# A change to a kernel

A Trainium2 kernel in raw Bass. Each change is traced through the code before it is run; then its result is given, and at the end why.

## The inputs

From the reference program:

~~~python
kernel_name = 'mk_sandwich_d1_jaxref_r4_80e32a'
_drawn_inputs = setup_inputs
def setup_inputs(seed: int=0):
    np.random.seed(seed)
    _w = jnp.asarray
    def _L0_attn_setup():
        import jax, jax.numpy as jnp
        import numpy as np
        EPS = 1e-06
        def _l2_norm(t):
            inv = 1.0 / jnp.linalg.norm(t, ord=2, axis=-2)
            return t * inv[:, None, :]
        key = jax.random.key(seed)
        ks = jax.random.split(key, 8)
        B, C, D = (16, 512, 256)
        s = 1.0 / np.sqrt(D)
        return {'x': jax.random.normal(ks[0], (B, C, D), dtype=jnp.float32), 'Wq': jax.random.normal(ks[1], (D, D), dtype=jnp.float32) * s, 'bq': jnp.zeros((D,), dtype=jnp.float32), 'Wk': jax.random.normal(ks[2], (D, D), dtype=jnp.float32) * s, 'bk': jnp.zeros((D,), dtype=jnp.float32), 'Wv': jax.random.normal(ks[3], (D, D), dtype=jnp.float32) * s, 'bv': jnp.zeros((D,), dtype=jnp.float32), 'gamma': jax.random.normal(ks[4], (1,), dtype=jnp.float32) * 0.1}
    _L0_attn_in = _L0_attn_setup()
    def _L0_ffn_setup():
        import jax, jax.numpy as jnp
        import numpy as np
        B, S, D, E, H, DO = (4, 512, 256, 8, 1024, 256)
        TOP_K = 2
        LN_EPS = 1e-05
        key = jax.random.key(seed)
        ks = jax.random.split(key, 9)
        s = 0.02
        return {'x': jax.random.normal(ks[0], (B, S, D), dtype=jnp.float32), 'W1': jax.random.normal(ks[1], (E, D, H), dtype=jnp.float32) * s, 'b1': jnp.zeros((E, H), dtype=jnp.float32), 'W2': jax.random.normal(ks[2], (E, H, DO), dtype=jnp.float32) * s, 'b2': jnp.zeros((E, DO), dtype=jnp.float32), 'gate_W': jax.random.normal(ks[3], (D, E), dtype=jnp.float32) * s, 'shared_W': jax.random.normal(ks[4], (D, DO), dtype=jnp.float32) * s, 'shared_b': jnp.zeros((DO,), dtype=jnp.float32), 'gamma': jnp.ones((DO,), dtype=jnp.float32), 'beta': jnp.zeros((DO,), dtype=jnp.float32)}
    _L0_ffn_in = _L0_ffn_setup()
    _d = {'L0_attn_x': _L0_attn_in['x'], 'L0_attn_Wq': _L0_attn_in['Wq'], 'L0_attn_bq': _L0_attn_in['bq'], 'L0_attn_Wk': _L0_attn_in['Wk'], 'L0_attn_bk': _L0_attn_in['bk'], 'L0_attn_Wv': _L0_attn_in['Wv'], 'L0_attn_bv': _L0_attn_in['bv'], 'L0_attn_gamma': _L0_attn_in['gamma'], 'L0_ffn_W1': _L0_ffn_in['W1'], 'L0_ffn_b1': _L0_ffn_in['b1'], 'L0_ffn_W2': _L0_ffn_in['W2'], 'L0_ffn_b2': _L0_ffn_in['b2'], 'L0_ffn_gate_W': _L0_ffn_in['gate_W'], 'L0_ffn_shared_W': _L0_ffn_in['shared_W'], 'L0_ffn_shared_b': _L0_ffn_in['shared_b'], 'L0_ffn_gamma': _L0_ffn_in['gamma'], 'L0_ffn_beta': _L0_ffn_in['beta']}
    _x0 = _d['L0_attn_x']
    _d['L0_attn_x'] = jax.random.normal(jax.random.fold_in(jax.random.key(seed), 1), (8, 512, 256), dtype=_x0.dtype)
    del _x0
    return _d
def setup_inputs(seed=0):
    import zlib
    import numpy as np
    out = dict(_drawn_inputs(seed))
    spreads = {'L0_attn_bq': (0.0, 2.0),
     'L0_attn_bk': (0.0, 2.0),
     'L0_attn_bv': (0.0, 2.0),
     'L0_ffn_b1': (0.0, 0.1),
     'L0_ffn_b2': (0.0, 0.1),
     'L0_ffn_shared_b': (0.0, 0.1),
     'L0_ffn_gamma': (1.0, 0.2),
     'L0_ffn_beta': (0.0, 0.1)}
    factors = {'L0_attn_Wq': 34.271, 'L0_attn_Wk': 33.859, 'L0_attn_Wv': 36.575}
    for name, (base, spread) in spreads.items():
        noise = np.random.default_rng([zlib.crc32(name.encode()), seed]).standard_normal(out[name].shape)
        drawn = base * np.exp(spread * noise) if base else spread * noise
        out[name] = jnp.asarray(drawn.astype(out[name].dtype))
    for name, factor in factors.items():
        out[name] = (out[name] * factor).astype(out[name].dtype)
    return out
~~~

## The kernel

This version passes the check below. Parts that the changes do not touch are left out, as marked.

~~~python
from contextlib import ExitStack
import concourse.bass as bass
from concourse import mybir
from concourse.alu_op_type import AluOpType as ALU
ACT = mybir.ActivationFunctionType
AX = mybir.AxisListType
F32 = mybir.dt.float32
F16 = mybir.dt.float16
I32 = mybir.dt.int32
P = 128
EPS_LN = 1e-5
EPS_TAILOR = 1e-6
SX = 2048.0
TOP = 32768.0
ROUTE = 496
PICKS, PLACES = 11, 14
KAPPA = 0.0625
NORMS, TAILOR = 3, 3
SETUP_V = 14
EV_BOUNDS, EV = 4, 9
EXP_MASK = 0x7F800000
EXP_FLIP = float(0x7F000000)
BT = 256
# ... lines 24 to 31 stand in the diff
    T = C // P
    NF = D // P
    NH = H // P
    TOK = B * C
    NG = TOK // P
    NB = 2 * TOK // BT + E - 1
    PAIRS = 2 * TOK
    RB = TOK // BT
    SLOTS = (E * RB + NB - 2 * TOK // BT) * BT
    PAD_COLS = SLOTS // P
    KEPT = 7
    LENT = 4
    EARLY = -(-(2 * C * FIRST - E * (BT - 1)) // BT)
    LATER = NB - EARLY
# ... lines 46 to 59 left out
    with ctx:
# ... lines 61 to 78 left out
        block_at = sb("block_at", [P, NB + 1], I32)
# ... lines 80 to 105 left out
        tab = sb("tab", [P, 3, E], F32)
        slot_i = sb("slot_i", [P, B, 2, T], I32)[:, :, :, :]
        pay = sb("pay", [P, B, T, 2, 4], I32)[:, :, :, :, :]
        ej_i = sb("ej_i", [P, NB + 1], I32)
        tb = sb("tb", [P, ROWS, HALVES, 4], I32)
# ... lines 111 to 176 left out
        both = routing_buf([P, T, E], F16)
# ... lines 178 to 188 left out
        block_no = routing_buf([P, NB], F32)
        over = routing_buf([P, NB], F32)
# ... lines 191 to 209 left out
        banks = ctx.enter_context(nc.psum_tensor("banks", [P, 8 * 512], F32))
        PS = [banks[:, i * 512:(i + 1) * 512] for i in range(8)]
        GRAM_PS, TURN_PS, SMALL_PS, COS_PS = PS[0], PS[1], PS[2], PS[5]
        AWQ_PS = PS[3].rearrange("p (f d) -> p f d", f=NF)
        AWK_PS = PS[4].rearrange("p (f d) -> p f d", f=NF)
        MIX_PS = banks[:, 3 * 512:5 * 512].rearrange("p (f n) -> p f n", f=NF)
        Z_PS = banks[:, 6 * 512:8 * 512].rearrange("p (t d) -> p t d", t=T)
        SHARED_PS = [PS[0], PS[1]]
        NORM_AT, SUM_AT, COUNT_AT, EXPERT_AT = 0, 2 * NF, 8, 8 + (T + 1) * E
# ... lines 219 to 225 left out
        rows_in = [sem(f"rows_in{k}") for k in range(ROWS)]
        y_stored = [sem(f"y_stored{k}") for k in range(2)]
        y_ps = sem("y_ps")
        tail_in = [sem(f"tail_in{b}") for b in range(B - 1)]
        u_in = sem("u_in")
        final_in = sem("final_in")
# ... lines 232 to 239 left out
        y_ready = sem("y_ready")
# ... lines 241 to 249 left out
        y_biased = sem("y_biased")
# ... lines 251 to 360 left out
        def settle(eng):
            eng.sem_inc(passed, 1)
# ... lines 363 to 370 left out
        def w1_part(e, k):
            return W[:, bass.ds(e * WE, 2 * NF * H)].rearrange("p (f k n) -> p f k n", f=NF, k=2)[:, :, k, :]
        def w2_part(e, k):
            return W[:, bass.ds(e * WE + 2 * NF * H, 2 * NH * D)].rearrange("p (j k n) -> p j k n", j=NH, k=2)[:, :, k, :]
# ... lines 375 to 377 left out
        xg = zf([P, 2 * HALVES, 2 * D], F16)
        xbT = zf([P, 2 * NF * 2, BT], F16)
        h32 = zf([P, 2, 2 * BT], F32)
        y32 = zf([P, 2 * HALVES, D], F32)
        hhl = stage[:, :].bitcast(F16).rearrange("p (q j k n) -> p q j k n", q=2, j=NH, k=2)
        b2e = zone[:, 0:E * D]
# ... lines 384 to 389 left out
        mvt = [paid[:, k * 2 * NG:(k + 1) * 2 * NG].rearrange("p (g c) -> p g c", c=2) for k in range(2)]
        sdt = [paid[:, (4 + k) * NG:(5 + k) * NG] for k in range(2)]
        cft = [paid[:, (6 + k) * NG:(7 + k) * NG] for k in range(2)]
        slots = slot_i.rearrange("p b k t -> p (b k t)").bitcast(F32)
        shift_i = slots[:, 0:NG]
        shift_o = slots[:, NG:2 * NG]
        LATE_PS = PS[7]
        def x_rows(b):
            return X[:, (b % RING) * T:(b % RING + 1) * T, :]
        def x_tile(b, t):
            return X[:, (b % RING) * T + t, :]
        def group_of(groups, tile):
            return [n for n, (lo, hi) in enumerate(groups) if lo <= tile < hi][0]
        def turned_bank(b, f):
# ... lines 404 to 409 stand in the diff
        xrows = x_in.rearrange("b (p t) d -> b p (t d)", t=T)
        outrows = out.rearrange("b (p t) d -> b p (t d)", t=T)
        xfv = xf_rows.rearrange("(b p t) d -> b p (t d)", p=P, t=T)
        uv = u_rows.rearrange("(b p t) d -> b p t d", p=P, t=T)
        LEAVE = (0, 1, 3, 2)
        def mm3(pe, o, lh, ll, rh, rl, first, last):
            pe.matmul(o, lh, rh, start=first, stop=False)
            pe.matmul(o, lh, rl, start=False, stop=False)
            return pe.matmul(o, ll, rh, start=False, stop=last)
        def tokens(b):
            return b if 0 <= b < B else None
        def expert(i):
            return i if 0 <= i < E else None
        def slot(i):
# ... lines 424 to 426 left out
        def _(sp):
# ... lines 428 to 495 left out
            tv = table.rearrange("(j h p) c -> j p h c", p=P, h=HALVES)
            def load_rows(j):
                at0 = sp.value_load(block_at[0:1, j:j + 1], min_val=0, max_val=SLOTS // BT - 1)
                if j >= ROWS:
                    sp.wait_ge(y_stored[j % 2], 16 * HALVES * ((j - ROWS) // 2 + 1))
                sp.dma_start(tb[:, j % ROWS, :, :], tv[bass.ds(at0, 1)].squeeze(0)).then_inc(rows_in[j % ROWS], 16)
# ... lines 502 to 511 left out
            for j in range(2, ROWS):
# ... lines 513 to 521 left out
            sp.dma_start(b2e, b2.rearrange("e d -> (e d)").partition_broadcast(P)).then_inc(b2_in, 16)
# ... lines 523 to 525 left out
            def fetch_u(b):
                sp.wait_ge(u_stored, 16 * B)
                sp.wait_ge(gap_ready, B)
                sp.wait_ge(x1_stored, 16 * B)
                sp.wait_ge(xf_ready, T * B)
                sp.wait_ge(u_in, 16 * b)
                if b >= RING + 2:
                    sp.wait_ge(blocks_ready, 3)
                sp.dma_start(ub[b].rearrange("p t d -> p (t d)"), ubv[b]).then_inc(u_in, 16)
            for j in range(ROWS, NB):
                if j == EARLY:
                    sp.wait_ge(blocks_ready, 2)
                    sp.wait_ge(table_rest, 16 * 2 * T * (B - FIRST))
                load_rows(j)
# ... lines 540 to 546 stand in the diff
            for k in range(2):
                sp.dma_start(last_y[k].rearrange("p t d -> p (t d)"), yv[k, B - 1]).then_inc(final_in, 16)
            for k in range(2):
                sp.wait_ge(final_sum, 5 + k)
                sp.dma_start(out[B - 1].rearrange("(p t) d -> p t d", t=T)[:, 2 * k:2 * k + 2, :],
                             ub[B - 1][:, 2 * k:2 * k + 2, :]).then_inc(stored, 16)
            sp.wait_ge(stored, 16 * 2)
            sp.wait_ge(out_added, 16 * (B - 1))
        @block.gpsimd
        def _(g):
            g.memset(eps[:, 0:1], EPS_LN / SX / SX).then_inc(consts_set, 1)
            g.memset(eps[:, 2:3], EPS_LN).then_inc(consts_set, 1)
            g.memset(eps[:, 1:2], 4 * EPS_LN).then_inc(consts_set, 1)
            g.memset(ident32, 0.0).then_inc(identity_set, 1)
# ... lines 561 to 586 left out
            g.iota(block_no, [[1, NB]], base=0, channel_multiplier=0, allow_small_or_imprecise_dtypes=True).then_inc(block_consts, 1)
# ... lines 588 to 597 left out
            def place(b):
# ... lines 599 to 602 left out
                settle(g)
                link = chain(g, placed, PLACES * b)
                link(g.tensor_tensor(rank, counts[:, 0:T * E].rearrange("p (t e) -> p t e", e=E), place_of.unsqueeze(1).broadcast_to([P, T, E]), ALU.add))
                link(g.tensor_tensor(place_of, place_of, counts[:, T * E:(T + 1) * E], ALU.add))
                for k in range(2):
                    link(g.tensor_tensor(by_expert, pick[b % 2][k], rank, ALU.mult))
                    over_experts(link, slot_f, by_expert, ALU.add)
                    settle(g)
                    link(g.tensor_copy(slot_i[:, b, k, :], slot_f))
                settle(g)
# ... lines 613 to 618 left out
            def write_slots(b, t):
                for k in range(2):
                    g.indirect_dma_start(out=table, out_offset=bass.IndirectOffsetOnAxis(ap=slot_i[:, b, k, t:t + 1], axis=0),
                                         in_=pay[:, b, t, k, :], in_offset=None).then_inc(table_first if b < FIRST else table_rest, 16)
            def gather(j):
                g.wait_ge(rows_in[j % ROWS], 16 * (j // ROWS + 1))
                if j == 0:
                    g.wait_ge(xf_stored, 16 * FIRST)
                if j == EARLY:
                    g.wait_ge(xf_stored, 16 * B)
                if j >= 2:
                    g.wait_ge(xb_turned, j - 1)
                settle(g)
                for h in range(HALVES):
# ... lines 633 to 641 stand in the diff
            for b in range(B - 2):
                place(b)
                if b >= FIRST - 1:
                    keep_places(b)
                g.wait_ge(placed, PLACES * (b + 1))
                settle(g)
                write_slots(b, 0)
                g.wait_ge(mix_ps, b + 3)
                if b + 3 == B:
                    gather(0)
                    gather(1)
                write_slots(b, 1)
                g.wait_ge(z_ps, b + 3)
                write_slots(b, 2)
# ... lines 656 to 661 left out
            def add_rows(b, k):
                if k == 0:
                    done = 4 * (b + 1) + E - 1
                    g.wait_ge(u_gelu, b + 1)
                    g.wait_ge(y_stored[0], 16 * HALVES * ((done + 1) // 2))
                    g.wait_ge(y_stored[1], 16 * HALVES * (done // 2))
                else:
                    g.wait_ge(tail_in[b], 16)
                g.dma_start(ub[b].rearrange("p t d -> p (t d)"), yv[k, b], accum_op=ALU.add).then_inc(tail_in[b], 16)
            def add_out(b):
                g.wait_ge(last_normed, T * (b + 1))
                g.wait_ge(x1_stored, 16 * B)
                g.dma_start(outrows[b], ub[b].rearrange("p t d -> p (t d)"), accum_op=ALU.add).then_inc(out_added, 16)
            for j in range(NB):
                scatter(j)
                if j + 4 < NB:
                    gather(j + 4)
                if j == 4 or j == 6:
                    place(B - 2 + (j - 4) // 2)
                    keep_places(B - 2 + (j - 4) // 2)
                    g.wait_ge(placed, PLACES * (B - 1 + (j - 4) // 2))
                    settle(g)
                if 4 <= j < 8:
                    write_slots(B - 2 + (j - 4) // 2, j % 2 * 2)
                    write_slots(B - 2 + (j - 4) // 2, j % 2 * 2 + 1)
                if j == 26:
                    for b in range(5):
                        add_rows(b, 0)
                if j == 27:
                    for b in range(5):
                        add_rows(b, 1)
                if j in (30, 34):
# ... lines 694 to 700 stand in the diff
            pe.wait_ge(identity_set, 2)
            pe.wait_ge(wqk_shifted, 1)
            for f in range(NF):
                for j in range(2 * NF):
                    mm = pe.transpose(MIX_PS[:, f, j * P:(j + 1) * P], wqk_n[:, j, f * P:(f + 1) * P], ident32)
            mm.then_inc(wqk_turned, 1)
            pe.wait_ge(consts_set, 6)
            def grams(b):
                pe.wait_ge(xs_ready, T * (b + 1))
                pe.wait_ge(gram_ready, b)
                pe.wait_ge(u_ready, past(T * (b - 2)))
                for i in range(NF):
                    for t in range(T):
                        mm = pe.matmul(GRAM_PS[:, i * D:(i + 1) * D], xs[:, t, i * P:(i + 1) * P], xs[:, t, :], start=(t == 0), stop=(t == T - 1))
                mm.then_inc(gram_ps, 1)
            def turn_x(b, f):
# ... lines 717 to 720 left out
                for t in range(T):
                    mm = pe.transpose(TURN_PS[:, t * P:(t + 1) * P], xs[:, t, f * P:(f + 1) * P], ident32)
                mm.then_inc(x_turned, 1)
            def weigh(b):
# ... lines 725 to 728 left out
                for k, (o, name) in enumerate(((AWQ_PS, awq_ps), (AWK_PS, awk_ps))):
                    for i in range(NF):
                        for l in range(NF):
                            mm = pe.matmul(o[:, i, :], gram[:, l, i * P:(i + 1) * P], wqkT[:, l, k * D:(k + 1) * D], start=(l == 0), stop=(l == NF - 1))
                    mm.then_inc(name, 1)
            def column_norms(b):
# ... lines 735 to 742 left out
                for c in range(NF):
                    for l in range(NF):
                        mm = pe.matmul(SMALL_PS[:, SUM_AT + c:SUM_AT + c + 1], uq[:, l, c * P:(c + 1) * P], ones32[:, 0:1], start=(l == 0), stop=(l == NF - 1))
                mm.then_inc(norms_ps, 1)
            def cosines(b):
                pe.wait_ge(uq_ready, b + 1)
                pe.wait_ge(mixT_ready, b)
                for l in range(NF):
                    for f in range(NF):
                        mm = pe.matmul(COS_PS[:, l * D:(l + 1) * D], wqkT[:, f, D + l * P:D + (l + 1) * P], uq[:, f, :], start=(f == 0), stop=(f == NF - 1))
                mm.then_inc(cosines_ps, 1)
            def mix(b):
                pe.wait_ge(cosines_ready, NF * (b + 1))
                pe.wait_ge(vsum_ready, 1)
                for n in range(NF):
                    for l in range(NF):
                        mm = pe.matmul(MIX_PS[:, n, 0:D + 1], gk[:, l, n * P:(n + 1) * P], wv1[:, l, 0:D + 1], start=(l == 0), stop=(l == NF - 1))
                mm.then_inc(mix_ps, 1)
            def turn_mix(b):
                pe.wait_ge(mix_scaled, NF * (b + 1))
                pe.wait_ge(mixT_ready, b)
                for f in range(NF):
                    for n in range(NF):
                        mm = pe.transpose(COS_PS[:, f * D + n * P:f * D + (n + 1) * P], ymix[:, n, f * P:(f + 1) * P], ident32)
                mm.then_inc(mix_turned, 1)
            def attend(b):
# ... lines 769 to 771 left out
                for t in range(T):
                    for f in range(NF):
                        mm = pe.matmul(Z_PS[:, t, :], xT[b % 2][:, f, t * P:(t + 1) * P], mixT[:, f, :], start=(f == 0), stop=(f == NF - 1))
                mm.then_inc(z_ps, 1)
            def turn_xf(b, f):
# ... lines 777 to 788 left out
                for t in range(T):
                    for k in range(2):
                        mm = pe.transpose(bank[:, (k * T + t) * P:(k * T + t + 1) * P], xfhl[:, t, k, f * P:(f + 1) * P], ident[:, :])
                mm.then_inc(xf_turned, 1)
            def shared(b, n):
# ... lines 794 to 802 left out
                for f in range(NF):
                    mm3(pe, o, xfT[:, f, 0, ts], xfT[:, f, 1, ts], sgs[:, f, 0, :], sgs[:, f, 1, :], f == 0, False)
                for k in range(2):
                    mm = pe.matmul(o, row2048, srow[:, k, :], start=False, stop=(k == 1))
                mm.then_inc(shared_ps, 1)
# ... lines 808 to 813 left out
            def count(b):
# ... lines 815 to 828 left out
                for n in range(T):
                    mm = pe.matmul(o, ones16[:, :], both[:, n, :], start=(n == 0), stop=(n == T - 1))
                mm.then_inc(counts_ps, 1)
            def turn(j):
                pe.wait_ge(gathered[j % 2], 16 * HALVES * (j // 2 + 1))
# ... lines 834 to 837 left out
                for f in range(NF):
                    for k in range(2):
                        for h in range(HALVES):
                            at0 = ((f * 2 + k) * HALVES + h) * P
                            mm = pe.transpose(PS[4][:, :].bitcast(F16)[:, at0:at0 + P],
                                              xg[:, j % 2 * HALVES + h, k * D + f * P:k * D + (f + 1) * P], ident[:, :])
                mm.then_inc(xb_turned, 1)
# ... lines 845 to 879 left out
            for l in range(NF):
                mm = pe.matmul(COS_PS[:, 0:D], ones32[:, :], wv1[:, l, 0:D], start=(l == 0), stop=(l == NF - 1))
            mm.then_inc(wv_sums_ps, 1)
# ... lines 883 to 902 left out
            mine = {}
            def fetch_expert(j):
                if j == EARLY:
                    pe.wait_ge(blocks_ready, 3)
                mine[j] = pe.value_load(ej_i[0:1, j:j + 1], min_val=0, max_val=E - 1)
            def up(j, lo, hi):
                e = mine[j]
                pe.wait_ge(xb_ready, j + 1)
                for m in range(lo, hi):
                    if j >= 1:
                        pe.wait_ge(h_act, NH * (j - 1) + 2 * m + 2)
                    for r in range(2):
                        for f in range(NF):
                            ws = [W[:, bass.ds(e * WE + (f * 2 + k) * H + (2 * m + r) * P, P)] for k in range(2)]
                            xs_ = [xbT[:, (j % 2 * NF + f) * 2 + k, :] for k in range(2)]
                            mm = mm3(pe, PS[m][:, r * BT:(r + 1) * BT], ws[0], ws[1], xs_[0], xs_[1], f == 0, f == NF - 1)
                    mm.then_inc(h_ps, 1)
            def down(j, h):
                e = mine[j]
                if h == 0 and j >= 2:
                    pe.wait_ge(y_biased, j - 1)
                if j == 1:
                    pe.wait_ge(x1_ready, T * B)
                for m in range(NH):
# ... lines 927 to 933 stand in the diff
            fetch_expert(0)
            up(0, 0, 4)
            fetch_expert(1)
            turn(1)
            up(1, 0, 4)
            fetch_expert(2)
            turn_xf(B - 1, 1)
            turn(2)
            down(0, 0)
            turn_xf(B - 1, 0)
            down(0, 1)
            up(2, 0, 2)
            shared(B - 1, 0)
# ... lines 947 to 954 left out
            for j in range(3, NB):
# ... lines 956 to 960 left out
                if j + 1 < NB:
                    turn(j + 1)
                down(j - 1, 0)
                if j + 1 < NB:
                    fetch_expert(j + 1)
                down(j - 1, 1)
            down(NB - 1, 0)
            down(NB - 1, 1)
        @block.scalar
        def _(a):
            a.wait_ge(consts_set, 6)
            a.preload_act_table(ACT.Sqrt)
            def spread(which, name, need, epsc, scale):
                a.wait_ge(need[0], need[1])
                settle(a)
                a.activation(sd[:, which, :], mv[:, which, :, 1], ACT.Sqrt, bias=eps[:, epsc:epsc + 1], scale=scale).then_inc(name, 1)
            def gram_out(b):
                a.wait_ge(gram_ps, b + 1)
                a.wait_ge(awk_ps, b)
                settle(a)
                a.activation(gram.rearrange("p f d -> p (f d)"), GRAM_PS, ACT.Copy).then_inc(gram_ready, 1)
            def xT_out(b, f):
                a.wait_ge(x_turned, NF * b + f + 1)
                a.wait_ge(z_ps, past(b - 1))
                settle(a)
                a.activation(xT[b % 2][:, f, :], TURN_PS, ACT.Copy).then_inc(xT_ready, 1)
            def uq_out(b):
# ... lines 988 to 991 left out
                settle(a)
                a.activation(uq, AWQ_PS, ACT.Copy).then_inc(uq_ready, 1)
            def norms(b):
                a.wait_ge(norms_ps, b + 1)
                a.wait_ge(norm_steps, NORMS * b)
                settle(a)
                a.activation(kn[:, :], SMALL_PS[:, NORM_AT:NORM_AT + 2 * NF], ACT.Sqrt).then_inc(norms_ready, 1)
            def cosines_out(b):
# ... lines 1000 to 1002 left out
                settle(a)
                for l in range(NF):
                    a.activation(gk[:, l, :], COS_PS[:, l * D:(l + 1) * D], ACT.Copy, scale=rk[:, NF + l:NF + l + 1]).then_inc(cosines_ready, 1)
            def mix_scale(b):
                a.wait_ge(mixed, NF * (b + 1))
                a.wait_ge(tailor_steps, TAILOR * (b + 1))
                settle(a)
                for n in range(NF):
                    a.activation(ymix[:, n, :], ymix[:, n, :], ACT.Copy, scale=dn[:, n:n + 1]).then_inc(mix_scaled, 1)
            def xf_high(b):
# ... lines 1013 to 1015 left out
                settle(a)
                a.activation(xfhl[:, :, 0, :], xf, ACT.Copy).then_inc(xf_high_ready, 1)
            def xfT_out(b):
                a.wait_ge(xf_turned, 2 * b + 2)
                a.wait_ge(shared_ps, T * b)
                settle(a)
                a.activation(xfT[:, 0, :, :].rearrange("p k c -> p (k c)"), turned_bank(b, 0).bitcast(F16), ACT.Copy).then_inc(xfT_first, 1)
            def shared_out(b, n):
# ... lines 1024 to 1027 left out
                settle(a)
                a.activation(u[:, t, :], shared_bank(b, t)[:, 0:DE], ACT.Copy, scale=der[:, 0:1]).then_inc(u_ready, 1)
            def second_weight(b):
                a.wait_ge(gap_ready, b + 1)
                a.wait_ge(placed, past(PLACES * (b - 1)))
                settle(a)
                a.activation(second[b % 2], gap[b % 2], ACT.Exp, scale=der[:, 1:2]).then_inc(second_ready, 1)
            def totals_out(i):
                a.wait_ge(totals_ps, i + 1)
                a.wait_ge(expert_steps, EV * i)
                settle(a)
                a.activation(etot, SMALL_PS[:, EXPERT_AT:EXPERT_AT + 3], ACT.Copy).then_inc(totals_ready, 1)
            def counts_out(b):
                a.wait_ge(counts_ps, b + 1)
                a.wait_ge(placed, PLACES * b)
                settle(a)
                a.activation(counts[:, 0:(T + 1) * E], count_bank(b)[:, COUNT_AT:COUNT_AT + (T + 1) * E], ACT.Copy).then_inc(counts_ready, 1)
            def w2_square(i):
# ... lines 1046 to 1051 left out
                settle(a)
                a.activation(w2_part(slot(i), 0), staged(1), ACT.Square, accum_out=essq[:, 1:2]).then_inc(w2_squares, 1)
            def w1_square(i):
                a.wait_ge(w1_in, 16 * (i + 1))
                settle(a)
                a.activation(w1_part(slot(i), 0), staged(0), ACT.Square, accum_out=essq[:, 0:1]).then_inc(w1_squares, 1)
                a.activation(bsq[:, :], b1T[:, TURN[i] * NH:(TURN[i] + 1) * NH], ACT.Square, accum_out=essq[:, 2:3]).then_inc(w1_squares, 1)
            def expert_scales(i):
# ... lines 1060 to 1062 left out
                settle(a)
                a.activation(escl[:, 0:3], ebnd[:, 0:3], ACT.Sqrt, scale=TOP * TOP).then_inc(expert_roots, 1)
            def w1_highs(i):
                a.wait_ge(expert_steps, EV * i + EV_BOUNDS + 1)
                a.wait_ge(w1_squares, 2 * (i + 1))
                settle(a)
                a.activation(w1_part(slot(i), 0), staged(0), ACT.Copy, scale=escl[:, 0:1]).then_inc(w1_high, 1)
            def w2_highs(i):
                a.wait_ge(expert_steps, EV * i + EV_BOUNDS + 1)
                a.wait_ge(w2_squares, i + 1)
                settle(a)
# ... lines 1074 to 1148 left out
            mine = {}
            def gelu(j, lo, hi):
                if lo == 0:
                    if j == EARLY:
                        a.wait_ge(blocks_ready, 3)
                    mine[j] = a.value_load(ej_i[0:1, j:j + 1], min_val=0, max_val=E - 1)
                e = mine[j]
                for m in range(lo, hi):
                    a.wait_ge(h_ps, NH // 2 * j + m + 1)
                    a.wait_ge(h_low, past(NH // 2 * j + m - 1))
                    settle(a)
                    for r in range(2):
                        a.activation(h32[:, m % 2, r * BT:(r + 1) * BT], PS[m][:, r * BT:(r + 1) * BT], ACT.Gelu,
                                     bias=b1T[:, bass.ds(e * NH + 2 * m + r, 1)], scale=tab[:, 0, bass.ds(e, 1)]).then_inc(h_act, 1)
                    if m == 0 and j >= 2:
                        a.wait_ge(y_ps, HALVES * (j - 1))
                    a.wait_ge(h_act, NH * j + 2 * m + 2)
                    a.activation(hhl[:, j % 2, 2 * m:2 * m + 2, 0, :], h32[:, m % 2, :].rearrange("p (r n) -> p r n", r=2), ACT.Copy,
                                 scale=tab[:, 1, bass.ds(e, 1)]).then_inc(h_high, 1)
            def gelu_shared(b):
                a.wait_ge(u_in, 16 * (b + 1))
                settle(a)
                a.activation(ub[b], ub[b], ACT.Gelu).then_inc(u_gelu, 1)
            def roots(k, n):
                lo, hi = (INNER_GROUPS, OUTER_GROUPS)[k][n]
                a.wait_ge((tail_mean, last_mean)[k], hi)
                settle(a)
                a.activation(sdt[k][:, lo:hi], mvt[k][:, lo:hi, 1], ACT.Sqrt, bias=eps[:, 1 + k:2 + k]).then_inc((tail_dev, last_dev)[k], 1)
            def inner_norm(b, lo=0, hi=T):
                a.wait_ge(tail_shift, group_of(INNER_GROUPS, b * T + lo) + 1)
                settle(a)
                for t in range(lo, hi):
                    at0 = b * T + t
                    a.activation(ub[b][:, t, :], ub[b][:, t, :], ACT.Identity, bias=shift_i[:, at0:at0 + 1], scale=cft[0][:, at0:at0 + 1]).then_inc(tail_normed, 1)
            def outer_norm(b, lo=0, hi=T):
                a.wait_ge(last_shift, group_of(OUTER_GROUPS, b * T + lo) + 1)
                settle(a)
                for t in range(lo, hi):
                    at0 = b * T + t
                    a.activation(ub[b][:, t, :], ub[b][:, t, :], ACT.Identity, bias=shift_o[:, at0:at0 + 1], scale=cft[1][:, at0:at0 + 1]).then_inc(last_normed, 1)
# ... lines 1189 to 1203 left out
            for j in range(3, NB):
                gelu(j, 0, 4)
                if j == 3:
                    counts_out(B - 2)
                if j == 4:
                    a.preload_act_table(ACT.Exp)
                    second_weight(B - 2)
                    second_weight(B - 1)
                    a.preload_act_table(ACT.Gelu)
                if j == 6:
                    counts_out(B - 1)
                if j >= 9 and j % 2 == 1 and (j - 9) // 2 < B:
                    gelu_shared((j - 9) // 2)
                if j == 31:
# ... lines 1218 to 1245 stand in the diff
            roots(1, 4)
            outer_norm(7, 0, 2)
            outer_norm(7, 2, 4)
        @block.vector
        def _(v):
            def stats(which, b, src, src_ready, st_name, mv_name):
                for t in range(T):
                    for n, c in src_ready(t):
                        v.wait_ge(n, past(c))
                    v.bn_stats(st[:, which, t, :], src(t)).then_inc(st_name, 1)
                for t in range(T):
                    v.wait_ge(st_name, T * b + t + 1)
                    v.bn_aggr(mv[:, which, t, :], st[:, which, t, :]).then_inc(mv_name, 1)
            def enter_stats(b):
                stats(0, b, lambda t: x_tile(b, t), lambda t: [(x_loaded, 16 * (b + 1))], enter_stats_t, enter_mean)
            def enter_factors(b):
# ... lines 1262 to 1264 left out
                v.scalar_tensor_tensor(mid[:, :], sd[:, 0, :], -KAPPA, mv[:, 0, :, 0], ALU.mult, ALU.add).then_inc(enter_factor, 1)
# ... lines 1266 to 1282 left out
            def tailor_factors(b):
# ... lines 1284 to 1286 left out
                link(v.tensor_scalar(pre[:, :], pre[:, :], float(D), None, ALU.add))
            def tailor(b):
# ... lines 1289 to 1292 left out
                link(v.tensor_tensor(dn[:, :], dn[:, :], pre[:, :], ALU.add))
                link(v.reciprocal(dn[:, :], dn[:, :]))
            def mix_out(b):
# ... lines 1296 to 1298 left out
                for n in range(NF):
                    v.scalar_tensor_tensor(ymix[:, n, :], MIX_PS[:, n, 0:D], gq[:, n:n + 1], vsum, ALU.mult, ALU.add).then_inc(mixed, 1)
            def mixT_out(b):
                v.wait_ge(mix_turned, b + 1)
                v.wait_ge(z_ps, b)
                v.tensor_tensor(mixT, COS_PS.rearrange("p (f d) -> p f d", f=NF), ident2, ALU.add).then_inc(mixT_ready, 1)
            def attended(b):
                stats(1, b, lambda t: Z_PS[:, t, :], lambda t: [(z_ps, b + 1)], z_stats_t, z_mean)
            def residual(b):
# ... lines 1308 to 1311 left out
                for t in range(T):
                    x = x_tile(b, t)
                    v.scalar_tensor_tensor(x, Z_PS[:, t, :], cf[:, 1, t:t + 1], x, ALU.mult, ALU.add).then_inc(x1_ready, 1)
# ... lines 1315 to 1335 left out
            def pick_experts(b):
# ... lines 1337 to 1342 left out
                for k in range(2):
# ... lines 1344 to 1348 left out
                    if k == 0:
                        link(v.scalar_tensor_tensor(logit, pick[b % 2][0], -3e38, logit, ALU.mult, ALU.add))
                assert link.count[0] == PICKS
                v.tensor_tensor(both, pick[b % 2][0], pick[b % 2][1], ALU.add).then_inc(both_ready, 1)
                v.tensor_tensor(gap[b % 2], best[1], best[0], ALU.subtract).then_inc(gap_ready, 1)
            def shares(b):
# ... lines 1355 to 1357 left out
                v.tensor_scalar(total, second[b % 2], 1.0, 0.5, ALU.add, ALU.mult).then_inc(total_ready, 1)
                v.wait_ge(total_ready, b + 1)
                v.reciprocal(share[b % 2], total).then_inc(share_ready, 1)
            def expert_bounds(i):
# ... lines 1362 to 1364 left out
                link(v.scalar_tensor_tensor(ebnd[:, 2:3], etot[:, 0:1], float(D), etot[:, 2:3], ALU.mult, ALU.add))
# ... lines 1366 to 1369 left out
            def expert_tables(i):
# ... lines 1371 to 1374 left out
                link(v.tensor_scalar(einv[:, 0:3].bitcast(I32), escl[:, 0:3].bitcast(I32), -1.0, EXP_FLIP, ALU.mult, ALU.add))
                link(v.tensor_scalar(tab[:, 0, e:e + 1], einv[:, 0:1], 1.0 / SX, None, ALU.mult))
                link(v.tensor_copy(tab[:, 1, e:e + 1], escl[:, 2:3]))
                link(v.tensor_tensor(tab[:, 2, e:e + 1], einv[:, 1:2], einv[:, 2:3], ALU.mult))
# ... lines 1379 to 1387 left out
            def first_chosen():
# ... lines 1389 to 1395 left out
                link(v.tensor_tensor_scan(bend, one8, nblk, 0.0, ALU.mult, ALU.add))
# ... lines 1397 to 1400 left out
            def first_blocks():
                link = chain(v, block_steps, 8)
                mine = passed_first
                link(v.tensor_tensor(mine, block_of(EARLY), bend.unsqueeze(1).broadcast_to([P, EARLY, E]), ALU.is_ge))
                link(v.tensor_reduce(over[:, 0:EARLY], mine, AX.X, ALU.add))
                link(v.tensor_scalar(ej_i[:, 0:EARLY], over[:, 0:EARLY], float(E - 1), None, ALU.min))
                link(v.tensor_scalar(nblk, nblk, -1.0, float(RB), ALU.mult, ALU.add))
                link(v.tensor_tensor(mine, mine, nblk.unsqueeze(1).broadcast_to([P, EARLY, E]), ALU.mult))
                link(v.tensor_reduce(over[:, 0:EARLY], mine, AX.X, ALU.add))
                v.tensor_tensor(block_at[:, 0:EARLY], over[:, 0:EARLY], block_no[:, 0:EARLY], ALU.add).then_inc(blocks_ready, 1)
                assert link.count[0] == 6
            def later_blocks():
# ... lines 1413 to 1416 left out
                link(v.tensor_scalar(tops_i, tops[:, 1:n + 1, :], float(BT - 1), None, ALU.add))
# ... lines 1418 to 1422 left out
                link(v.tensor_tensor_scan(ends, ones_by, lens.rearrange("p c e -> p (c e)"), 0.0, ALU.mult, ALU.add))
                link(v.tensor_scalar(home_at, first_slot, 1.0 / BT, None, ALU.mult))
                link(v.tensor_tensor(base[:, 0:SEGS].rearrange("p (c e) -> p c e", e=E), tops[:, 1:n + 1, :], home_at.unsqueeze(1).broadcast_to([P, n, E]), ALU.add))
                link(v.tensor_tensor(base[:, 0:SEGS], base[:, 0:SEGS], ends, ALU.subtract))
                link(v.tensor_scalar(base[:, SEGS:SEGS + 1], ends[:, SEGS - 1:SEGS], -1.0, float(E * RB), ALU.mult, ALU.add))
# ... lines 1428 to 1430 left out
                link(v.tensor_reduce(over[:, 0:LATER], passed_by, AX.X, ALU.add))
                link(v.tensor_scalar(over[:, 0:LATER], over[:, 0:LATER], base[:, 0:1], None, ALU.add))
                v.tensor_tensor(block_at[:, EARLY:NB], over[:, 0:LATER], block_no[:, 0:LATER], ALU.add).then_inc(blocks_ready, 1)
# ... lines 1434 to 1436 left out
            def later_experts():
# ... lines 1438 to 1444 left out
                link(v.tensor_reduce(over[:, 0:LATER], passed_by, AX.X, ALU.add))
                v.tensor_copy(ej_i[:, EARLY:NB], over[:, 0:LATER]).then_inc(blocks_ready, 1)
# ... lines 1447 to 1496 left out
            for j, (n, w, need) in enumerate(((2 * NF, wqk_n, (wqk_in, 64)), (NF, wv1[:, :, 0:D], (wv_in, 16)))):
                at_ = slice(j * 2 * NF, j * 2 * NF + n)
                v.wait_ge(need[0], need[1])
                link(v.tensor_reduce(wsum[:, at_], w, AX.X, ALU.add))
# ... lines 1501 to 1503 left out
                v.tensor_tensor(w, w, wsum[:, at_].unsqueeze(2).broadcast_to([P, n, D]), ALU.add).then_inc((wqk_shifted, wv_shifted)[j], 1)
# ... lines 1505 to 1508 left out
            link(v.tensor_tensor(bnd[:, 0:1], bnd[:, 0:1], bnd[:, 2:3], ALU.add))
# ... lines 1510 to 1513 left out
            link(v.tensor_scalar(inv[:, 0:2].bitcast(I32), scl[:, 0:2].bitcast(I32), -1.0, EXP_FLIP, ALU.mult, ALU.add))
# ... lines 1515 to 1526 left out
            mine = {}
            def split(j, lo, hi):
                if lo == 0:
                    if j == EARLY:
                        v.wait_ge(blocks_ready, 3)
                    mine[j] = v.value_load(ej_i[0:1, j:j + 1], min_val=0, max_val=E - 1)
                e = mine[j]
                if j >= 2:
                    v.wait_ge(y_ps, HALVES * (j - 1))
                for m in range(lo, hi):
                    o = [hhl[:, j % 2, 2 * m:2 * m + 2, k, :] for k in range(2)]
                    src = h32[:, m % 2, :].rearrange("p (r n) -> p r n", r=2)
                    v.wait_ge(h_high, NH // 2 * j + m + 1)
                    v.scalar_tensor_tensor(o[1], src, tab[:, 1, bass.ds(e, 1)], o[0], ALU.mult, ALU.subtract).then_inc(h_low, 1)
            def turned_block(j):
                v.wait_ge(xb_turned, j + 1)
                if j >= 2:
                    v.wait_ge(h_ps, NH // 2 * (j - 1))
                q = j % 2
                v.tensor_copy(xbT[:, q * NF * 2:(q + 1) * NF * 2, :].rearrange("p a n -> p (a n)"), PS[4][:, :].bitcast(F16)).then_inc(xb_ready, 1)
            def result(j):
                e = mine[j]
                v.wait_ge(y_ps, HALVES * (j + 1))
                if j >= 2:
                    v.wait_ge(y_stored[j % 2], 16 * HALVES * (j // 2))
                yq = y32[:, j % 2 * HALVES:(j % 2 + 1) * HALVES, :]
                v.scalar_tensor_tensor(yq, PS[5 + j % 2][:, :].rearrange("p (h d) -> p h d", h=HALVES), tab[:, 2, bass.ds(e, 1)],
                                       b2e[:, bass.ds(e * D, D)].unsqueeze(1).broadcast_to([P, HALVES, D]), ALU.mult, ALU.add).then_inc(y_biased, 1)
                v.wait_ge(y_biased, j + 1)
                v.wait_ge(rows_in[j % ROWS], 16 * (j // ROWS + 1))
# ... lines 1557 to 1562 stand in the diff
                v.wait_ge(table_rest, 16 * 2 * T * (B - FIRST))
                v.wait_ge(tail_mean, T * b + lo)
                for t in range(lo, hi):
                    v.bn_stats(st[:, 0, t, :], ub[b][:, t, :]).then_inc(tail_stats_t, 1)
                for t in range(lo, hi):
                    v.wait_ge(tail_stats_t, T * b + t + 1)
                    v.bn_aggr(mvt[0][:, b * T + t, :], st[:, 0, t, :]).then_inc(tail_mean, 1)
            def outer_stats(b, lo=0, hi=T):
                v.wait_ge(tail_beta, b + 1 + lo // 2)
                v.wait_ge(last_mean, T * b + lo)
                for t in range(lo, hi):
                    v.bn_stats(st[:, 1, t, :], ub[b][:, t, :]).then_inc(last_stats_t, 1)
                for t in range(lo, hi):
                    v.wait_ge(last_stats_t, T * b + t + 1)
                    v.bn_aggr(mvt[1][:, b * T + t, :], st[:, 1, t, :]).then_inc(last_mean, 1)
            def inner_factors(n):
                lo, hi = INNER_GROUPS[n]
                v.wait_ge(tail_dev, n + 1)
                v.reciprocal(cft[0][:, lo:hi], sdt[0][:, lo:hi]).then_inc(tail_factor, 1)
                v.wait_ge(tail_factor, n + 1)
                v.scalar_tensor_tensor(shift_i[:, lo:hi], mvt[0][:, lo:hi, 0], -1.0, cft[0][:, lo:hi], ALU.mult, ALU.mult).then_inc(tail_shift, 1)
            def gamma_beta(b, lo=0, hi=T):
                v.wait_ge(tail_normed, T * b + hi)
                v.wait_ge(tail_rows_in, 16 * 2)
                o = ub[b][:, lo:hi, :]
                v.tensor_tensor(o, o, lngb[:, 0, :].unsqueeze(1).broadcast_to([P, hi - lo, D]), ALU.mult).then_inc(tail_gamma, 1)
                v.wait_ge(tail_gamma, b + 1 + lo // 2)
                v.tensor_tensor(o, o, lngb[:, 1, :].unsqueeze(1).broadcast_to([P, hi - lo, D]), ALU.add).then_inc(tail_beta, 1)
            def outer_factors(n):
                lo, hi = OUTER_GROUPS[n]
# ... lines 1593 to 1597 left out
                v.tensor_tensor(shift_o[:, lo:hi], shift_o[:, lo:hi], c2[:, lo:hi], ALU.add).then_inc(last_shift, 1)
            def add_last(lo, hi):
                o = ub[B - 1][:, lo:hi, :]
                for k in range(2):
                    v.tensor_tensor(o, o, last_y[k][:, lo:hi, :], ALU.add).then_inc(final_sum, 1)
# ... lines 1603 to 1609 left out
            split(0, 0, 2)
            xf_low(B - 1)
            split(0, 2, 4)
            xfT_out(B - 1)
            turned_block(2)
            split(1, 0, 4)
            pick_experts(B - 2)
            v.wait_ge(b2_in, 16)
            result(0)
            split(2, 0, 4)
            turned_block(3)
            result(1)
            pick_experts(B - 1)
            for j in range(3, NB):
# ... lines 1624 to 1629 stand in the diff
                    shares(B - 2)
                    shares(B - 1)
                if j == 9:
                    later_blocks()
                if j == 10:
                    later_experts()
                if j == 29:
                    inner_stats(0)
                    inner_stats(1)
                if j == 30:
                    inner_stats(2)
                    inner_stats(3)
                    inner_stats(4)
                if j == 31:
# ... lines 1644 to 1661 stand in the diff
            outer_factors(2)
            v.wait_ge(final_in, 16 * 3)
            v.wait_ge(u_gelu, B)
            add_last(0, 2)
# ... lines 1666 to 1673 stand in the diff
            outer_stats(7, 2, 4)
            outer_factors(3)
            outer_factors(4)
            for k in range(2):
                v.wait_ge(last_normed, T * (B - 1) + 2 * k + 2)
                o = ub[B - 1][:, 2 * k:2 * k + 2, :]
                v.tensor_tensor(o, o, last_x[:, 2 * k:2 * k + 2, :], ALU.add).then_inc(final_sum, 1)
_OUT = ((8, 512, 256), "float32")
_INS = ["L0_attn_x", "L0_attn_Wq", "L0_attn_bq", "L0_attn_Wk", "L0_attn_bk", "L0_attn_Wv", "L0_attn_bv", "L0_attn_gamma",
        "L0_ffn_W1", "L0_ffn_b1", "L0_ffn_W2", "L0_ffn_b2", "L0_ffn_gate_W", "L0_ffn_shared_W", "L0_ffn_shared_b",
        "L0_ffn_gamma", "L0_ffn_beta"]
def kernel(**inputs):
    import numpy as _np
    import concourse.bacc as _bacc
# ... lines 1688 to 1699 left out
~~~

## The check

Each version is built for the chip and then run in the instruction-level simulator with its race detector on. The run must end, and the outputs must be finite and agree with the reference within bounds. A version can fail by a data race, a semaphore race, a deadlock, NaN or inf, wrong values, a read of memory that it has not written, or a refusal by the build. The simulator fills memory that was never written with NaN and refuses most reads of bytes that still belong to an earlier tile.

## Change 1, to the kernel above

~~~diff
--- before.py
+++ after.py
@@ -24,8 +24,8 @@
 HALVES = BT // P
 FIRST = 5
 ROWS = 6
-INNER_GROUPS = ((0, 20), (20, 28), (28, 30), (30, 32))
-OUTER_GROUPS = ((0, 12), (12, 20), (20, 28), (28, 30), (30, 32))
+INNER_GROUPS = ((0, 20), (20, 24), (24, 28), (28, 30), (30, 32))
+OUTER_GROUPS = ((0, 8), (8, 20), (20, 28), (28, 30), (30, 32))
 def sandwich(nc, x_in, Wq, bq, Wk, bk, Wv, bv, gam, W1, b1, W2, b2, gate_W, shared_W, shared_b, lng, lnb, out):
     B, C, D = x_in.shape
     E, _, H = W1.shape
@@ -404,6 +404,8 @@
             return LATE_PS if b == B - 1 else (TURN_PS, GRAM_PS)[f]
         def shared_bank(b, t):
             return LATE_PS if b == B - 1 else SHARED_PS[t % 2]
+        def result_bank(j, h):
+            return PS[7] if j == NB - 1 and h == 1 else PS[5 + j % 2]
         def count_bank(b):
             return SMALL_PS if b + 2 < B else LATE_PS
         block = ctx.enter_context(nc.Block())
@@ -540,7 +542,7 @@
                 n = j - ROWS - 5
                 if 0 <= n < 2 * B and n % 2 == 0:
                     fetch_u(n // 2)
-            sp.wait_ge(y_ps, HALVES * NB)
+            sp.wait_ge(y_ps, HALVES * (NB - 1))
             sp.dma_start(last_x.rearrange("p t d -> p (t d)"), outrows[B - 1]).then_inc(final_in, 16)
             sp.wait_ge(y_stored[0], 16 * HALVES * ((NB + 1) // 2))
             sp.wait_ge(y_stored[1], 16 * HALVES * (NB // 2))
@@ -633,9 +635,13 @@
                     g.indirect_dma_start(out=xg[:, j % 2 * HALVES + h, :], out_offset=None, in_=xf_rows[0:FIRST * C, :] if j < EARLY else xf_rows,
                                          in_offset=bass.IndirectOffsetOnAxis(ap=tb[:, j % ROWS, h, 0:1], axis=0)).then_inc(gathered[j % 2], 16)
             def scatter(j):
-                g.wait_ge(y_ready, HALVES * (j + 1))
-                settle(g)
+                if j < NB - 1:
+                    g.wait_ge(y_ready, HALVES * (j + 1))
+                    settle(g)
                 for h in range(HALVES):
+                    if j == NB - 1:
+                        g.wait_ge(y_ready, HALVES * j + h + 1)
+                        settle(g)
                     g.indirect_dma_start(out=y_rows, out_offset=bass.IndirectOffsetOnAxis(ap=tb[:, j % ROWS, h, 1:2], axis=0),
                                          in_=y32[:, j % 2 * HALVES + h, :], in_offset=None).then_inc(y_stored[j % 2], 16)
             g.wait_ge(table_init, 16)
@@ -694,7 +700,10 @@
                     add_rows(5 + (j - 30) // 4, 0)
                 if j in (31, 35):
                     add_rows(5 + (j - 31) // 4, 1)
-            for b in range(B - 1):
+                if j == 36:
+                    add_out(0)
+            g.wait_ge(final_in, 16 * 3)
+            for b in range(1, B - 1):
                 add_out(b)
         @block.tensor
         def _(pe):
@@ -927,7 +936,7 @@
                     if h == 0 and m % 2 == 0:
                         pe.wait_ge(h_low, NH // 2 * j + m // 2 + 1)
                     ws = [W[:, bass.ds(e * WE + 2 * NF * H + (m * 2 + k) * D, D)] for k in range(2)]
-                    mm = mm3(pe, PS[5 + j % 2][:, h * D:(h + 1) * D], hhl[:, j % 2, m, 0, h * P:(h + 1) * P], hhl[:, j % 2, m, 1, h * P:(h + 1) * P],
+                    mm = mm3(pe, result_bank(j, h)[:, h * D:(h + 1) * D], hhl[:, j % 2, m, 0, h * P:(h + 1) * P], hhl[:, j % 2, m, 1, h * P:(h + 1) * P],
                              ws[0], ws[1], m == 0, m == NH - 1)
                 mm.then_inc(y_ps, 1)
             pe.wait_ge(back, 16 * AWAY)
@@ -1218,28 +1227,32 @@
                     a.preload_act_table(ACT.Sqrt)
                     roots(0, 0)
                     a.preload_act_table(ACT.Gelu)
-                if 32 <= j < 37:
-                    inner_norm(j - 32)
+                if j == 32:
+                    inner_norm(0)
+                if j in (33, 34):
+                    inner_norm(2 * j - 65)
+                    inner_norm(2 * j - 64)
                 if j == 36:
                     a.preload_act_table(ACT.Sqrt)
+                    roots(0, 1)
                     roots(1, 0)
                     a.preload_act_table(ACT.Gelu)
                 if j == 37:
+                    inner_norm(5)
                     outer_norm(0)
-                    outer_norm(1)
             a.preload_act_table(ACT.Sqrt)
+            roots(0, 2)
+            inner_norm(6)
             roots(1, 1)
-            roots(0, 1)
-            inner_norm(5)
-            inner_norm(6)
+            outer_norm(1)
             outer_norm(2)
             outer_norm(3)
             outer_norm(4)
             roots(1, 2)
             outer_norm(5)
             outer_norm(6)
-            roots(0, 2)
             roots(0, 3)
+            roots(0, 4)
             inner_norm(7, 0, 2)
             inner_norm(7, 2, 4)
             roots(1, 3)
@@ -1557,6 +1570,17 @@
                 for h in range(HALVES):
                     v.tensor_scalar(y32[:, j % 2 * HALVES + h, :], y32[:, j % 2 * HALVES + h, :], tb[:, j % ROWS, h, 2:3].bitcast(F32), None,
                                     ALU.mult).then_inc(y_ready, 1)
+            def last_result(h):
+                j = NB - 1
+                e = mine[j]
+                v.wait_ge(y_ps, HALVES * j + h + 1)
+                v.wait_ge(y_stored[j % 2], 16 * HALVES * (j // 2))
+                o = y32[:, j % 2 * HALVES + h, :]
+                v.scalar_tensor_tensor(o, result_bank(j, h)[:, h * D:(h + 1) * D], tab[:, 2, bass.ds(e, 1)], b2e[:, bass.ds(e * D, D)],
+                                       ALU.mult, ALU.add).then_inc(y_biased, 1)
+                v.wait_ge(y_biased, j + h + 1)
+                v.wait_ge(rows_in[j % ROWS], 16 * (j // ROWS + 1))
+                v.tensor_scalar(o, o, tb[:, j % ROWS, h, 2:3].bitcast(F32), None, ALU.mult).then_inc(y_ready, 1)
             def inner_stats(b, lo=0, hi=T):
                 if b < B - 1:
                     v.wait_ge(tail_in[b], 16 * 2)
@@ -1624,6 +1648,8 @@
                 split(j, 0, 2)
                 if j + 1 < NB:
                     turned_block(j + 1)
+                if j == 38:
+                    gamma_beta(5)
                 split(j, 2, 4)
                 result(j - 1)
                 if j == 5:
@@ -1644,18 +1670,21 @@
                     inner_factors(0)
                 if 32 <= j < 37:
                     gamma_beta(j - 32)
-                if 33 <= j < 38:
-                    outer_stats(j - 33)
+                if j == 33:
+                    inner_stats(5)
+                if 34 <= j < 38:
+                    outer_stats(j - 34)
                 if j == 36:
+                    inner_factors(1)
                     outer_factors(0)
                 if j == 37:
-                    inner_stats(5)
+                    inner_stats(6)
                 if j == 38:
-                    inner_stats(6)
-            inner_factors(1)
+                    inner_factors(2)
+            last_result(0)
+            outer_stats(4)
+            last_result(1)
             outer_factors(1)
-            result(NB - 1)
-            gamma_beta(5)
             gamma_beta(6)
             outer_stats(5)
             outer_stats(6)
@@ -1666,8 +1695,8 @@
             inner_stats(7, 0, 2)
             add_last(2, 4)
             inner_stats(7, 2, 4)
-            inner_factors(2)
             inner_factors(3)
+            inner_factors(4)
             gamma_beta(7, 0, 2)
             outer_stats(7, 0, 2)
             gamma_beta(7, 2, 4)
~~~

### Trace

1. Hunks in order.
   - `INNER_GROUPS` gains (20,24),(24,28); `OUTER_GROUPS` begins (0,8),(8,20).
   - `result_bank` sends block NB-1, half 1 to PS[7].
   - SP's `y_ps` wait before the `last_x` load drops by 2.
   - `scatter` waits per half for the last block.
   - `add_out(0)` moves to j=36, and the others follow a wait on `final_in`.
   - `down` uses `result_bank`.
   - The ScalarE order of `inner_norm`, `roots` and `outer_norm` changes.
   - `last_result(h)` is new and replaces `result(NB-1)`.
   - `gamma_beta(5)`, `inner_stats(5)`, `inner_stats(6)`, `outer_stats` and the factors move on VectorE.

2. Constants: T=4, NF=2, NH=8, NB=32+7=39, EARLY=ceil(3080/256)=13. The last block is j=38, which is even: PS[5], y32 halves 0 and 1, `tb` row 38%6=2.

3. Can the last block's PSUM accesses collide? `down(38, 0)` waits `y_biased` >= 37, so `result(36)` has read PS[5]. It writes PS[5] columns 0:256. `down(38, 1)` writes PS[7] columns 256:512, while `last_result(0)` reads PS[5]. The Trainium skill (PSUM page) counts collisions by bank and quadrant, so different banks are clean. Each half begins with `m == 0` as start and ends at m=7. `up` uses PS[0..3] and `turn` uses PS[4]. LATE_PS is PS[7]. Its last printed reader is `counts_out(B - 1)` in ScalarE iteration j=6, long before the later `h_act` waits that PE passes. No overlap remains.

4. Do the counts of `last_result` fit? Results 0..37 give `y_biased`=38, and the new waits are 38+h+1 = 39, 40, each met only after its own increment. `y_ps` stands at 76 after block 37; the waits are 77 and 78. `y_ready` stands at 76; `scatter(38)` waits 77 and 78. `y_stored[0]` >= 32*19=608 means the even scatters 0..36, 19 of them. `rows_in[2]` >= 16*7 covers loads 2,8,...,38, seven of them. All exact.

5. Is each half's operand legal? `o` is [P,D], the bank slice is [P,256], and `b2e[:, bass.ds(e * D, D)]` is [P,256]. One input is in PSUM and the other in SBUF. The scalar is a [P,1] slice of `tab`. The half-0 scatter reads y32 half 0 while VectorE writes half 1, which is disjoint.

6. ScalarE and VectorE, first trips. `roots(0,0)` at j=31 needs `tail_mean` 20, set by VectorE j=30. `inner_norm(0)` at j=32 gives `tail_normed` 4. At j=33, 2j-65=1 and 2j-64=2; at j=34 they are 3 and 4. `gamma_beta(j-32)` needs 4,8,12,16,20 at j=32..36, and each is met by a ScalarE iteration of the same or an earlier j.

7. Can `inner_stats(5)` at j=33 stall? It needs `tail_in[5]` >= 32. `add_rows(5,0)` runs at GpSimd j=30 with done=31: `y_stored[0]` 16 scatters (0..30) and `y_stored[1]` 15 scatters (1..29). `add_rows(5,1)` follows `scatter(31)`, fed by `result(31)` in VectorE j=32. That lies before j=33. `inner_stats(6)` at j=37 needs `scatter(35)`, fed by `result(35)` at j=36. Both are satisfied. The `tail_mean` waits 20 and 24 also protect the statistics scratch.

8. ScalarE j=36: `roots(0,1)` needs `tail_mean` 24 from j=33; `roots(1,0)` needs `last_mean` 8 from `outer_stats(0)` and `outer_stats(1)` at VectorE j=34 and 35. VectorE j=36 then runs `inner_factors(1)` (`tail_dev` 2) and `outer_factors(0)`. ScalarE j=37: `inner_norm(5)` starts at tile 20, group 1, so `tail_shift` 2; `outer_norm(0)` needs `last_shift` 1. Neither is a cycle.

9. Does `gamma_beta(5)` between the two splits of j=38 block `gelu(38)`? It needs `tail_normed` 24, which `inner_norm(5)` gives in ScalarE j=37, before `gelu(38)`. `tail_gamma` is 5 before it and waits 6. It is safe there.

10. GpSimd at j=36: `add_out(0)` waits `last_normed` 4, which comes from ScalarE j=37 after `gelu(37)`. `gather(38)` was issued at j=34, so PE can reach `up(37)` and `up(38)`. `result(37)` needs only odd scatters through 35. Nothing before `outer_norm(0)` needs `scatter(37)`, so the early wait cannot close a loop. ub[0] is read after its four normalizations.

11. End of ScalarE: `roots(0,2)` needs 28, from `inner_stats(6)` at j=37. VectorE `inner_factors(2)` at j=38 needs `tail_dev` 3; `gelu(38)` depends on splits already issued. `inner_norm(6)` is group 2, so 3. `roots(1,1)` needs `last_mean` 20 from `outer_stats(4)`, which follows `last_result(0)`. `outer_norm(1)` is tile 4, group 0. `outer_norm(2..4)` need `last_shift` 2 from `outer_factors(1)`. `roots(1,2)` needs 28 from `outer_stats(5)` and `outer_stats(6)`. `gamma_beta(6)` has `tail_normed` 28.

12. Batch 7: `roots(0,3)` and `roots(0,4)` need `tail_mean` 30 and 32; `inner_factors(3)`, `inner_factors(4)` need `tail_dev` 4 and 5; `inner_norm(7,...)` groups 3 and 4 need `tail_shift` 4 and 5. `tail_gamma` waits are 8 and 9, with seven earlier increments. `roots(1,3)` and `roots(1,4)` keep their places. The outer groups still tile 0..32 without a gap.

13. `final_in` reaches 48: one `last_x` and two `last_y` loads. The `last_y` loads wait on `y_stored` 640 and 608, all from scatters that GpSimd issues before it waits on `final_in`. No deadlock. `out_added` collects 1+6=7 increments of 16, matching SP's 16*(B-1).

14. Is the earlier `last_x` load safe? `y_ps` 76 means `down(37,1)` finished. PE issues `up(38)` before `down(37, 0)`, and matmuls complete in program order by the Trainium skill's TensorE page, so all reads of xbT are over; `turn(38)` is over as well, freeing xg. Still live are W, part q=0 of `hhl`, h32, `b2e` and y32. The definition of `last_x` is in a left-out line. Its size, 4 KiB per partition, fits xbT or xg, but the placement cannot be read. The source `outrows[B - 1]` is covered by the `x1_stored` wait in `fetch_u`.

15. Activation tables: after j=36 Gelu is preloaded again, so `gelu(37)` and `gelu(38)` have it. The Sqrt load comes after the loop, and only Identity and Sqrt follow. Values stay the same because the regrouping changes only column ranges.

16. Weighing: every printed count closes, and no cycle or bank collision was found. The riskiest new access is the `last_x` load under `y_ps` 76, supported by the order of `up(38)` before `down(37, 0)` but resting on an unprinted placement. The next riskiest, PS[7] in `down(38, 1)`, is closed by `return PS[7] if j == NB - 1 and h == 1` with its older readers long finished. The forecast is a pass.

Verdict before the run: it passes the check (chance of passing: 83 in 100).

### Result

The version passed the check. It also gave the right result on a Trainium2 chip.

## Why change 1 passed

A near version failed with a data race:

~~~text
PsumBankConflict: PSUM bank conflict (core 0): DVE READ(banks) and the earlier PE WRITE(banks) both use PSUM bank 5, partitions 0-31, and nothing orders them: the earlier instruction is PE instruction #5020 and engine DVE is only synchronized with PE instructions through #4996.
Prior Instruction I-19649 :  PE Matmult out=[dt.float32@banks_set+2816:[[4096, 128], [1, 256]]] in=[dt.float16@W_set:R[PE_tmp_19615][[65536, 128], [1, 256]], dt.float16@stage_set+3968:[[8192, 128], [1, 128]]] start_tensor_calc=False stop_tensor_calc=True tile_size=(128, 128) tile_position=(0, 0)  update:S[y_ps]++1
[cut]
~~~

From that version to this one:

~~~diff
--- before.py
+++ after.py
@@ -405,4 +405,6 @@
         def shared_bank(b, t):
             return LATE_PS if b == B - 1 else SHARED_PS[t % 2]
+        def result_bank(j, h):
+            return PS[7] if j == NB - 1 and h == 1 else PS[5 + j % 2]
         def count_bank(b):
             return SMALL_PS if b + 2 < B else LATE_PS
@@ -935,5 +937,5 @@
                         pe.wait_ge(h_low, NH // 2 * j + m // 2 + 1)
                     ws = [W[:, bass.ds(e * WE + 2 * NF * H + (m * 2 + k) * D, D)] for k in range(2)]
-                    mm = mm3(pe, PS[5 + j % 2][:, h * D:(h + 1) * D], hhl[:, j % 2, m, 0, h * P:(h + 1) * P], hhl[:, j % 2, m, 1, h * P:(h + 1) * P],
+                    mm = mm3(pe, result_bank(j, h)[:, h * D:(h + 1) * D], hhl[:, j % 2, m, 0, h * P:(h + 1) * P], hhl[:, j % 2, m, 1, h * P:(h + 1) * P],
                              ws[0], ws[1], m == 0, m == NH - 1)
                 mm.then_inc(y_ps, 1)
@@ -1575,5 +1577,5 @@
                 v.wait_ge(y_stored[j % 2], 16 * HALVES * (j // 2))
                 o = y32[:, j % 2 * HALVES + h, :]
-                v.scalar_tensor_tensor(o, PS[5 + j % 2][:, h * D:(h + 1) * D], tab[:, 2, bass.ds(e, 1)], b2e[:, bass.ds(e * D, D)],
+                v.scalar_tensor_tensor(o, result_bank(j, h)[:, h * D:(h + 1) * D], tab[:, 2, bass.ds(e, 1)], b2e[:, bass.ds(e * D, D)],
                                        ALU.mult, ALU.add).then_inc(y_biased, 1)
                 v.wait_ge(y_biased, j + h + 1)
~~~

The easiest place to break is `last_result(0)`. It reads half 0 of the last block while PE runs `down(38, 1)`. It waits only `y_ps` >= 38·2+0+1 = 77, which orders VectorE after half 0 and not after half 1. `return PS[7] if j == NB - 1 and h == 1 else PS[5 + j % 2]` puts half 1 in another bank, and `last_result(1)` reads that bank only at 78.

The near version kept both halves in PS[5]. The message's write at element 2816 = 5·512 + 256 is half 1. Its stationary offset 3968 fits parity 0, m = 7, the low part, columns from 128. Each half takes 8·3 = 24 matmuls, so #4996 = #5020 − 24 is the end of half 0, exactly as far as a wait of 77 reaches. Disjoint columns do not help: the message names the bank, and the Trainium skill's PSUM page makes same bank and quadrant a collision on the chip too.

The kernel before the change was protected by `v.wait_ge(y_ps, HALVES * (j + 1))`, 78, before one read of both halves. PS[7] is free by then: its last printed reader is `counts_out(B - 1)`, in ScalarE's iteration 6.

The trace in hindsight. The forecast was right. Step 3 decided it: halves in different banks, with the bank's older users finished. Step 4 supplies the wait values 77 and 78, which recount correctly.

Step 14 rests on left-out lines: the definition of `last_x`, and the place of `up(38)` ahead of `down(37, 0)`. The result settles that doubt for the simulator's race check, and the chip's output was also right. Step 16 ranked that load above the bank split, while the near version's run shows that both halves in one bank are a real hazard, which the bank split removes.

To carry over. When a wait for a whole PSUM result is split into a wait per part, check that the part still being written by TensorE lies in another bank than the part being read; disjoint columns of one bank and quadrant still collide.
